# A change to a kernel

A Trainium2 kernel in raw Bass. Each change is traced through the code before it is run; then its result is given, and at the end why.

## The inputs

From the reference program:

~~~python
kernel_name = 'mk_gnn_resnorm_d2_gnn_r32_95b544'
~~~

The reference program's inputs, by name, type and shape:

~~~text
x: float32 [50000, 64]
src: int32 [100000]
dst: int32 [100000]
L0_gnn_gamma: float32 [64]
L0_gnn_beta: float32 [64]
L0_gnn_W1: float32 [128, 128]
L0_gnn_b1: float32 [128]
L0_gnn_W2: float32 [128, 64]
L0_gnn_b2: float32 [64]
L1_gnn_U: float32 [64, 64]
L1_gnn_V: float32 [64, 64]
~~~

## The kernel

This version passes the check below. Parts that the changes do not touch are left out, as marked.

~~~python
import concourse.bass as bass
from concourse import mybir
from contextlib import ExitStack
F32 = mybir.dt.float32
BF16 = mybir.dt.bfloat16
I32 = mybir.dt.int32
ALU = mybir.AluOpType
ACT = mybir.ActivationFunctionType
AX = mybir.AxisListType
N = 50000
E = 100000
C = 64
HID = 128
P = 128
EPS = 1e-5
S = 4
GE = S * P
U = 4
G = U * -(-E // (U * GE))
T = G * S
EP = G * GE
IDX_COLS = T + U * S
MW = P // 2 + 1
D = 4
DM = D * P
# ... lines 26 to 31 stand in the diff
XRC = XR // XC
XB = 6
# ... lines 34 to 39 stand in the diff
               gamma, beta, W1, b1, W2, b2, U_t, V_t, out):
    y_dram = nc.dram_tensor("y_dram", [MP, 2 * C], F32, kind="Internal").ap()
    mask_dram = nc.dram_tensor("mask_dram", [2, EP], BF16, kind="Internal").ap()
    ctx = ExitStack()
    with ctx:
        def sb(name, shape, dt=F32):
            return ctx.enter_context(nc.sbuf_tensor(name, shape, dt))
        def sem(name):
            return ctx.enter_context(nc.semaphore(name))
        agg = sb("agg", [P, MP])
        ident = sb("ident", [P, P])
# ... lines 51 to 64 left out
        wh = sb("wh", [P, HID])
        w2 = sb("w2", [HID, C])
        b1c = sb("b1c", [P, 1])
        b1f = sb("b1f", [P, 1])
        b2c = sb("b2c", [P, 1])
        gam = sb("gam", [P, 1])
        bet = sb("bet", [P, 1])
        bdu = sb("bdu", [P, P])
        bdv = sb("bdv", [P, P])
        statrow = sb("statrow", [P, 2, 2, C])
# ... lines 75 to 81 stand in the diff
        masks = [sb(f"masks{u}", [P, GE], BF16) for u in range(U)]
        hid = [sb(f"hid{i}", [P, GE]) for i in range(2)]
# ... lines 84 to 108 stand in the diff
        s_pool = sem("pool_constants")
        s_const = sem("dve_constants")
# ... lines 111 to 124 left out
        s_idx = [sem(f"idx_loaded{h}") for h in range(2)]
        s_gather = [sem(f"gathered{u}") for u in range(U)]
# ... lines 127 to 130 left out
        s_xs = sem("xs_copied")
        s_xd = sem("xd_scanned")
        s_h = sem("hidden_product")
        s_relu = sem("hidden_ready")
        s_m = sem("message_product")
        s_ms = sem("max_scanned")
# ... lines 137 to 140 left out
        s_add = sem("windows_added")
        s_idx1 = [sem(f"idx1_loaded{h}") for h in range(2)]
        s_gather1 = [sem(f"gathered1_{u}") for u in range(U)]
        s_hot1 = sem("onehot1_ready")
        s_sel1 = sem("windows1_ready")
# ... lines 146 to 168 stand in the diff
        y_nodes = y_dram.rearrange("(k p j) c -> k p (j c)", p=P, j=D)
        out_nodes = out.rearrange("(m r) c -> m (r c)", r=2).rearrange("(k p j) c -> k p (j c)", p=P, j=D)
        y_rows = y_dram.rearrange("m (r c) -> (m r) c", r=2)
        x_stat = x[0:XR * P, :].rearrange("(p n) c -> p (n c)", p=P)
        xs_view = agg[:, 0:XR * C]
        x_tail = agg[0:XT, XR * C:XR * C + C]
# ... lines 175 to 177 left out
        def _(sp):
            for h in range(2):
                sp.dma_start(idx[h][:, :], src_cols[:, 2 * S * h:2 * S * (h + 1)]).then_inc(s_idx[h], 16)
# ... lines 181 to 184 left out
            sp.wait_ge(s_maskrows, 32)
            def load_masks(g, u, reuse):
                if reuse:
                    sp.wait_ge(s_ms, g - U + 1)
                for row, lo in ((1, 0), (0, C)):
                    sp.dma_start(masks[u][lo:lo + C, :],
                                 mask_dram[row:row + 1, bass.ds(g * GE, GE)].to_broadcast([C, GE])
                                 ).then_inc(s_mask[u], 16)
            def load_idx(it, h, gathered, loaded):
                for u in (2 * h, 2 * h + 1):
                    sp.wait_ge(gathered[u], it * S * 16 + S * 16)
                sp.dma_start(idx[h][:, :],
                             src_cols[:, bass.ds(it * (U * S) + (U * S + 2 * S * h), 2 * S)]).then_inc(loaded[h], 16)
            def body0(it, reuse):
                for h in range(2):
# ... lines 200 to 252 stand in the diff
                if u % 2 == 0:
                    pool.wait_ge(loaded[h], it * 16 + 16)
                pool.sem_inc(s_clear, 1)
                for s in range(S):
                    col = (u % 2) * S + s
                    pool.indirect_dma_start(out=xx[u][:, s, 0:C], out_offset=None, in_=table,
                                            in_offset=bass.IndirectOffsetOnAxis(ap=idx[h][:, col:col + 1], axis=0),
                                            ).then_inc(gathered[u], 16)
            for u in range(U):
                gather_group(0, u, x, s_idx, s_gather)
            with pool.Fori(1, G // U) as it:
# ... lines 264 to 297 stand in the diff
                gather_group(0, u, y_rows, s_idx1, s_gather1)
            with pool.Fori(1, G // U) as it:
# ... lines 300 to 306 stand in the diff
                act.dma_start(dst[:, :], s_).then_inc(s_edges, 16)
            act.dma_start(mb[:, :], dst_low.to_broadcast([P, T])).then_inc(s_edges, 16)
# ... lines 309 to 313 left out
            act.dma_start(w2[:, :], W2).then_inc(s_weights, 16)
            act.dma_start(b1c[:, :], b1).then_inc(s_weights, 16)
            for lo in (0, C):
# ... lines 317 to 323 stand in the diff
            act.wait_ge(s_tab, 3)
            act.dma_start(mask_dram[0:1, :].rearrange("a (p n) -> (a p) n", p=P), carry_row[:, :]
# ... lines 326 to 328 left out
            for c in range(XC):
                act.wait_ge(s_cen, c + 1)
                v = xs_view[:, c * XRC * C:(c + 1) * XRC * C]
                act.activation(v, v, ACT.Square).then_inc(s_sq, 1)
            act.wait_ge(s_cen, XC + 1)
            act.activation(x_tail, x_tail, ACT.Square).then_inc(s_sq, 1)
            act.wait_ge(s_st, 6)
            act.activation(cols[:, 2:3], cols[:, 1:2], ACT.Sqrt, bias=epsc[:, :]).then_inc(s_std, 1)
            def mark(g, it, u, reuse):
                act.wait_ge(s_gather[u], it * (S * 16) + S * 16)
                if reuse:
                    act.wait_ge(s_t, g - U + 1)
                for s in range(S):
                    last = act.activation(xx[u][:, s, C:2 * C], xx[u][:, s, 0:C], ACT.Copy,
                                          scale=first[:, bass.ds(g * S + s, 1)])
                last.then_inc(s_pre, 1)
            def step(g, it, u, stages, reuse):
                if 1 in stages:
                    a, ua = g - 1, (u - 1) % U
# ... lines 348 to 360 stand in the diff
                    if reuse:
                        act.wait_ge(s_sel, d)
                    act.copy(mrow[:, :, :], ps_bt[:, :, 0:C]).then_inc(s_btc, 1)
                if 0 in stages:
                    mark(g, it, u, reuse)
            act.wait_ge(s_tab, 6)
            mark(0, 0, 0, False)
# ... lines 368 to 418 stand in the diff
            dve.tensor_tensor(carry_row[:, :], drow[:, :], dprow, ALU.is_equal).then_inc(s_tab, 1)
            dve.wait_ge(s_tab, 1)
            dve.tensor_scalar(reset_row[:, :], carry_row[:, :], 1.0, BIG, ALU.subtract, ALU.mult
# ... lines 422 to 427 left out
            dve.tensor_tensor(first[:, :], dcol[:, :], dprev[:, :], ALU.not_equal).then_inc(s_tab, 1)
            dve.wait_ge(s_tab, 5)
            dve.tensor_tensor(rel[:, :], dcol[:, :], mb2[:, :], ALU.subtract).then_inc(s_tab, 1)
            dve.tensor_tensor(rel_end[:, :], dcol[:, :], dnext[:, :], ALU.is_equal).then_inc(s_tab, 1)
            dve.wait_ge(s_tab, 8)
            dve.scalar_tensor_tensor(out=rel_end[:, :], in0=rel_end[:, :], scalar=-1000.0, in1=rel[:, :],
                                     op0=ALU.mult, op1=ALU.add).then_inc(s_tab, 1)
# ... lines 435 to 481 left out
            def add_windows(g, ps, ready, added):
                starts = window_starts(g)
                dve.wait_ge(ready, g + 1)
                for s in range(S):
                    w = agg[:, bass.ds(starts[s], MW)]
                    if s:
                        dve.wait_ge(added, g * S + s)
                    dve.tensor_tensor(w, w, ps[:, s, :], ALU.add).then_inc(added, 1)
# ... lines 490 to 494 left out
            def step(g, it, u, stages, reuse, first_a=False, first_b=False, first_d=False):
                if 1 in stages:
                    a, ua = g - 1, (u - 1) % U
                    ita = it if u else it - 1
                    dve.wait_ge(s_t, a + 1)
                    dve.wait_ge(s_mask[ua], ita * 32 + 32)
                    if reuse:
                        dve.wait_ge(s_h, a - U + 2)
# ... lines 503 to 509 stand in the diff
                    if reuse:
                        dve.wait_ge(s_sel, d)
                    build_onehot(d, 0, rel_end, s_hot)
                if 2 in stages:
                    b, i = g - 2, u % 2
                    dve.wait_ge(s_m, b + 1)
                    if reuse:
                        dve.wait_ge(s_bt, b - 1)
# ... lines 518 to 524 stand in the diff
                        dve.wait_ge(s_add, d * S)
# ... lines 526 to 577 stand in the diff
                        dve.wait_ge(s_sel1, g - 1)
                    build_onehot(g, u % 2, rel, s_hot1)
# ... lines 580 to 597 stand in the diff
                    ready(c)
                    v = xs_view[:, c * XRC * C:(c + 1) * XRC * C]
                    pe.matmul(ps[:, 0:w], ones[:, :], v[:, 0:w], start=(c == 0), stop=False)
                    with pe.Fori(1, XN) as n:
                        pe.matmul(ps[:, 0:w], ones[:, :], xs_view[:, bass.ds(n * w + c * XRC * C, w)],
                                  start=False, stop=False)
                ready(XC)
                pe.matmul(ps[:, 0:C], ones[0:XT, :], x_tail, start=False, stop=True).then_inc(done, 1)
            sum_rows(ps_sum, lambda c: pe.wait_ge(s_xl[c], 16), s_sum)
            sum_rows(ps_ssq, lambda c: pe.wait_ge(s_sq, c + 1), s_ssq)
            pe.wait_ge(s_st, 5)
            for q in range(2):
                last = pe.matmul(ps_cols[:, q:q + 1], statrow[0:1, q, :, :].rearrange("p a c -> p (a c)"),
                                 ones[0:1, 0:1], start=True, stop=True)
            last.then_inc(s_colp, 1)
            pe.wait_ge(s_st, 12)
            pe.matmul(ps_cols[:, 2:3], wa[C:P, :], cols[C:P, 6:7], start=True, stop=True).then_inc(s_bias, 1)
            pe.wait_ge(s_wready, 1)
            def step(g, u, stages, reuse, it=None):
                if 1 in stages:
# ... lines 618 to 635 stand in the diff
                    pe.wait_ge(s_ms, d + 1)
                    if reuse:
                        pe.wait_ge(s_btc, d)
                    for s in range(S):
                        last = pe.transpose(ps_bt[:, s, :], runmax[j][:, s * P:(s + 1) * P], ident[:, :])
                    last.then_inc(s_bt, 1)
# ... lines 642 to 649 stand in the diff
                    if reuse:
                        pe.wait_ge(s_add, d * S)
                    windows(lambda s: mrow[:, s, :], onehot[0], ps_sel, s_sel)
            def windows(rows, hot, ps, done):
                for s in range(S):
                    for r in range(2):
# ... lines 656 to 719 stand in the diff
    from concourse.bass_utils import run_bass_kernel_spmd
    def padded(a, before, count, fill):
        full = np.concatenate([np.full((1,), fill, a.dtype), a, np.full((count + 2 - a.shape[0],), fill, a.dtype)])
        return full[1 - before:1 - before + count]
# ... lines 724 to 756 left out
~~~

## The check

Each version is built for the chip and then run in the instruction-level simulator with its race detector on. The run must end, and the outputs must be finite and agree with the reference within bounds. A version can fail by a data race, a semaphore race, a deadlock, NaN or inf, wrong values, a read of memory that it has not written, or a refusal by the build. The simulator fills memory that was never written with NaN and refuses most reads of bytes that still belong to an earlier tile.

## Change 1, to the kernel above

~~~diff
--- before.py
+++ after.py
@@ -26,6 +26,14 @@
 K = -(-(N // 2) // DM)
 MP = K * DM
 NP = 2 * MP
+NEED = -(-(E - N + N - (K - 1) * 2 * DM + 2 * MW) // P)
+NEED_STEP = 2 * DM // P
+BODY_NODES = U * GE // (2 * DM)
+NODES_FROM = -(-(NEED + S) // (U * S))
+BODIES = G // U
+NODES_HEAD = 3
+Q_IN = BODY_NODES * (BODIES - NODES_FROM)
+assert BODY_NODES == 2 and NEED + NEED_STEP * (K - 1) <= T
 XR = N // P
 XT = N - XR * P
 XC = 5
@@ -34,6 +42,8 @@
 XN = XRC // XB
 assert XC * XRC == XR and XB * XN == XRC
 BIG = 3.0e38
+def live(g):
+    return not isinstance(g, int) or 0 <= g < K
 def reused(g):
     return not isinstance(g, int) or g >= 2
 def gnn_kernel(nc, x, src_cols, dst_cols, dst_prev_cols, dst_next_cols, dst_rows, dst_prev_rows, dst_low,
@@ -75,7 +85,6 @@
         cols = sb("cols", [P, 8])
         epsc = sb("epsc", [P, 1])
         zero = sb("zero", [P, 1])
-        half = sb("half", [P, 2 * D])
         idx = [sb(f"idx{h}", [P, 2 * S], I32) for h in range(2)]
         xx = [sb(f"xx{u}", [P, S, 2 * C]) for u in range(U)]
         xsxd = [sb(f"xsxd{u}", [P, GE]) for u in range(U)]
@@ -84,25 +93,25 @@
         runmax = [sb(f"runmax{i}", [P, GE]) for i in range(2)]
         mrow = sb("mrow", [P, S, C])
         onehot = [sb(f"onehot{i}", [P, S, 2 * MW]) for i in range(2)]
-        xt = [hid[i] for i in range(2)] + [sb(f"xt{i}", [P, DM]) for i in range(2)]
-        act_t = [xsxd[i] for i in range(2)]
-        y_t = [xsxd[2 + i] for i in range(2)]
-        cen = [sb(f"cen{i}", [P, DM]) for i in range(2)]
-        sq = [sb(f"sq{i}", [P, DM]) for i in range(2)]
+        cmat = sb("cmat", [P, P])
+        xt = [sb(f"xt{i}", [P, DM]) for i in range(2)]
+        in_t = [sb(f"in_t{i}", [P, DM]) for i in range(2)]
+        act_t = [sb(f"act_t{i}", [P, DM]) for i in range(2)]
+        sq = sb("sq", [P, DM])
         res = [sb(f"res{i}", [P, DM]) for i in range(2)]
-        ssum = sb("ssum", [P, 2, 2 * D])
-        nmean = sb("nmean", [P, 2, 2 * D])
         ssq = sb("ssq", [P, 2, 2 * D])
-        var = sb("var", [P, 2, 2 * D])
-        rstd = sb("rstd", [P, 2, 2 * D])
+        std = sb("std", [P, 2, 2 * D])
+        rstd = sb("rstd", [P, 2 * D])
         bank = [ctx.enter_context(nc.psum_tensor(f"bank{i}", [P, 512], F32)) for i in range(8)]
-        ps_xt = bank[0:2]
-        ps_h = bank[2:4]
-        ps_m = bank[4:6]
-        ps_bt = bank[6][:, :].rearrange("p (s c) -> p s c", s=S)
-        ps_sel = bank[7][:, 0:S * MW].rearrange("p (s m) -> p s m", s=S)
-        iota_p = bank[7][:, 320:320 + 2 * MW]
-        ps_sum, ps_ssq, ps_mean, ps_cols = bank[2], bank[3], bank[4][:, 0:C], bank[5]
+        ps_xt, ps_h, ps_m = bank[0], bank[1], bank[2]
+        ps_bt = bank[3][:, :].rearrange("p (s c) -> p s c", s=S)
+        ps_sel = bank[4][:, 0:S * MW].rearrange("p (s m) -> p s m", s=S)
+        iota_p = bank[4][:, 320:320 + 2 * MW]
+        ps_in = bank[5]
+        ps_cen = bank[6:8]
+        ps_sum, ps_ssq, ps_mean, ps_cols = bank[0], bank[1], bank[2][:, 0:C], bank[3]
+        ps_win = [b[:, 0:S * MW].rearrange("p (s m) -> p s m", s=S) for b in bank[0:2]]
+        ps_uv = bank[2]
         s_xl = [sem(f"x_loaded{c}") for c in range(XC + 1)]
         s_edges = sem("edge_tables_loaded")
         s_weights = sem("weights_loaded")
@@ -146,23 +155,30 @@
         s_add1 = sem("windows1_added")
         class NodeSems:
             def __init__(self, tag):
-                self.loaded = [sem(f"{tag}_rows_loaded{i}") for i in range(4)]
-                self.y_t = sem(f"{tag}_rows_transposed")
-                self.y_c = sem(f"{tag}_rows_transposed_copied")
-                self.z = sem(f"{tag}_uv_product")
+                self.loaded = [sem(f"{tag}_rows_loaded{i}") for i in range(2)]
+                self.t = sem(f"{tag}_rows_transposed")
+                self.copy = sem(f"{tag}_rows_copied")
+                self.uv = sem(f"{tag}_uv_product")
                 self.act = sem(f"{tag}_relu")
-                self.zero = sem(f"{tag}_agg_cleared")
-                self.back = sem(f"{tag}_transposed")
-                self.v = sem(f"{tag}_residual")
-                self.sum = sem(f"{tag}_sum")
-                self.nm = sem(f"{tag}_negmean")
                 self.cen = sem(f"{tag}_centred")
                 self.sq = sem(f"{tag}_squared")
                 self.ssq = sem(f"{tag}_squares_summed")
-                self.var = sem(f"{tag}_variance")
+                self.std = sem(f"{tag}_std")
                 self.rstd = sem(f"{tag}_rstd")
                 self.res = sem(f"{tag}_normed")
+                self.clear = sem(f"{tag}_agg_cleared")
                 self.stored = [sem(f"{tag}_stored{i}") for i in range(2)]
+        class Step:
+            def __init__(self, h, j):
+                self.h, self.j = h, j
+            def group(self, back):
+                return self.h * 2 + (self.j - back)
+            def slot(self, back):
+                return (self.j - back) % 2
+            def turns(self, back):
+                return self.h + (self.j - back) // 2
+        def node_steps_after(lag):
+            return [Step(q // 2, q % 2) for q in range(Q_IN, K + 3 + lag)]
         n0, n1 = NodeSems("n0"), NodeSems("n1")
         x_flat = x.rearrange("(m r) c -> m (r c)", r=2)
         x_nodes = x_flat.rearrange("(k p j) c -> k p (j c)", p=P, j=D)
@@ -200,53 +216,79 @@
                     for u in (2 * h, 2 * h + 1):
                         load_masks(it * U + u, u, reuse)
                     load_idx(it, h, s_gather, s_idx)
-            body0(0, False)
-            with sp.Fori(1, G // U) as it:
-                body0(it, True)
-            def node_pass(ns, src, dst, lag):
-                def step(k, u, load, reuse, store):
-                    if load:
-                        if reuse:
-                            sp.wait_ge(ns.v, k - 3)
-                        sp.dma_start(xt[u][:, :], src[bass.ds(k, 1), :, :].rearrange("k p c -> (k p) c")
-                                     ).then_inc(ns.loaded[u], 16)
-                    if store:
-                        sp.wait_ge(ns.res, k - lag - 1)
-                        sp.dma_start(dst[bass.ds(k - (lag + 2), 1), :, :].rearrange("k p c -> (k p) c"),
-                                     res[(u - lag) % 2][:, :]).then_inc(ns.stored[(u - lag) % 2], 16)
-                for k in range(U):
-                    step(k, k, True, False, k - lag - 2 >= 0)
-                with sp.Fori(1, K // U) as it:
-                    for u in range(U):
-                        step(it * U + u, u, True, True, True)
-                for k in range(K // U * U, K + lag + 2):
-                    step(k, k % U, k < K, True, True)
+            def node_step(q, ns, src, dst, lag):
+                if live(q.group(-1)):
+                    if reused(q.group(-1)):
+                        sp.wait_ge(ns.t, q.group(0))
+                    node_load(q.group(-1), q.slot(-1), ns, src)
+                if live(q.group(lag + 3)):
+                    sp.wait_ge(ns.res, q.group(lag + 2))
+                    sp.dma_start(dst[bass.ds(q.group(lag + 3) * -1 + (K - 1), 1), :, :].rearrange("k p c -> (k p) c"),
+                                 res[q.slot(lag + 3)][:, :]).then_inc(ns.stored[q.slot(lag + 3)], 16)
+            def node_load(g, i, ns, src):
+                sp.dma_start(xt[i][:, :], src[bass.ds(g * -1 + (K - 1), 1), :, :].rearrange("k p c -> (k p) c")
+                             ).then_inc(ns.loaded[i], 16)
+            def all_stored(ns):
                 for i in range(2):
                     sp.wait_ge(ns.stored[i], 16 * ((K + 1 - i) // 2))
-            sp.wait_ge(s_m, G)
-            node_pass(n0, x_nodes, y_nodes, 0)
+            def nodes0(h, j):
+                node_step(Step(h, j), n0, x_nodes, y_nodes, 0)
+            def nodes1(h, j):
+                node_step(Step(h, j), n1, y_nodes, out_nodes, 1)
+            def no_nodes(h, j):
+                pass
+            def body0(it, reuse, nodes):
+                for h in range(2):
+                    for u in (2 * h, 2 * h + 1):
+                        load_masks(it * U + u, u, reuse)
+                    load_idx(it, h, s_gather, s_idx)
+                    nodes(it - NODES_FROM, h)
+            body0(0, False, no_nodes)
+            with sp.Fori(1, NODES_FROM) as it:
+                body0(it, True, no_nodes)
+            node_load(0, 0, n0, x_nodes)
+            for it in range(NODES_FROM, NODES_FROM + NODES_HEAD):
+                body0(it, True, nodes0)
+            with sp.Fori(NODES_FROM + NODES_HEAD, BODIES) as it:
+                body0(it, True, nodes0)
+            for q in node_steps_after(0):
+                node_step(q, n0, x_nodes, y_nodes, 0)
+            all_stored(n0)
             for h in range(2):
                 sp.dma_start(idx[h][:, :], src_cols[:, 2 * S * h:2 * S * (h + 1)]).then_inc(s_idx1[h], 16)
-            for h in range(2):
-                load_idx(0, h, s_gather1, s_idx1)
-            with sp.Fori(1, G // U) as it:
+            node_load(0, 0, n1, y_nodes)
+            def body1(it, nodes):
                 for h in range(2):
                     load_idx(it, h, s_gather1, s_idx1)
-            node_pass(n1, y_nodes, out_nodes, 1)
+                    nodes(it - NODES_FROM, h)
+            body1(0, no_nodes)
+            with sp.Fori(1, NODES_FROM) as it:
+                body1(it, no_nodes)
+            for it in range(NODES_FROM, NODES_FROM + NODES_HEAD):
+                body1(it, nodes1)
+            with sp.Fori(NODES_FROM + NODES_HEAD, BODIES) as it:
+                body1(it, nodes1)
+            for q in node_steps_after(1):
+                node_step(q, n1, y_nodes, out_nodes, 1)
+            all_stored(n1)
             for h in range(2):
-                sp.wait_ge(s_idx[h], 16 * (G // U + 1))
-                sp.wait_ge(s_idx1[h], 16 * (G // U + 1))
+                sp.wait_ge(s_idx[h], 16 * (BODIES + 1))
+                sp.wait_ge(s_idx1[h], 16 * (BODIES + 1))
         @block.gpsimd
         def _(pool):
             pool.memset(ident[:, :], 0.0).then_inc(s_pool, 1)
             pool.memset(ones[:, :], 1.0).then_inc(s_pool, 1)
-            pool.memset(half[:, :], -0.5).then_inc(s_pool, 1)
             pool.memset(zero[:, :], 0.0).then_inc(s_pool, 1)
             pool.memset(bdu[:, :], 0.0).then_inc(s_pool, 1)
             pool.memset(bdv[:, :], 0.0).then_inc(s_pool, 1)
             pool.iota(iota_i[:, :], pattern=[[1, 2], [2, MW]], base=0, channel_multiplier=0).then_inc(s_pool, 1)
-            pool.wait_ge(s_pool, 7)
+            for lo in (0, C):
+                pool.memset(cmat[lo:lo + C, lo:lo + C], -1.0 / C).then_inc(s_pool, 1)
+                pool.memset(cmat[lo:lo + C, C - lo:P - lo], 0.0).then_inc(s_pool, 1)
+            pool.wait_ge(s_pool, 10)
             pool.affine_select(out=ident[:, :], in_=ident[:, :], compare_op=ALU.not_equal, fill=1.0,
+                               base=0, pattern=[[-1, P]], channel_multiplier=1).then_inc(s_pool, 1)
+            pool.affine_select(out=cmat[:, :], in_=cmat[:, :], compare_op=ALU.not_equal, fill=1.0 - 1.0 / C,
                                base=0, pattern=[[-1, P]], channel_multiplier=1).then_inc(s_pool, 1)
             def gather_group(it, u, table, loaded, gathered):
                 h = u // 2
@@ -264,34 +306,6 @@
                 for u in range(U):
                     pool.wait_ge(s_t, it * U + (u - U + 1))
                     gather_group(it, u, x, s_idx, s_gather)
-            def node_pass(ns, lag, clear):
-                def step(k, u, do_clear, norm, reuse):
-                    if do_clear:
-                        pool.wait_ge(ns.act, k + 1)
-                        pool.tensor_copy(agg[:, bass.ds(k * DM, DM)], zero[:, :].to_broadcast([P, DM])
-                                         ).then_inc(ns.zero, 1)
-                    if norm:
-                        i = (u - lag) % 2
-                        pool.wait_ge(ns.var, k - lag - 1)
-                        pool.tensor_tensor(rstd[:, i, :], var[:, i, :], half[:, :], ALU.pow).then_inc(ns.rstd, 1)
-                        pool.wait_ge(ns.rstd, k - lag - 1)
-                        if reuse is not None:
-                            pool.wait_ge(ns.stored[i], reuse)
-                        pool.tensor_tensor(res[i][:, :].rearrange("p (r c) -> p r c", c=C),
-                                           cen[i][:, :].rearrange("p (r c) -> p r c", c=C),
-                                           rstd[:, i, :].unsqueeze(2).to_broadcast([P, 2 * D, C]),
-                                           ALU.mult).then_inc(ns.res, 1)
-                def before(q):
-                    return 16 * (q // 2) if q >= 2 else None
-                for k in range(2 * U):
-                    step(k, k % U, clear, k - lag - 2 >= 0, before(k - lag - 2))
-                with pool.Fori(2, K // U) as it:
-                    for u in range(U):
-                        q = u - lag - 2
-                        step(it * U + u, u, clear, True, it * (16 * U // 2) + 16 * (q // 2))
-                for k in range(K // U * U, K + lag + 2):
-                    step(k, k % U, clear and k < K, True, before(k - lag - 2))
-            node_pass(n0, 0, True)
             for i in range(2):
                 pool.wait_ge(n0.stored[i], 16 * ((K + 1 - i) // 2))
             for u in range(U):
@@ -300,7 +314,6 @@
                 for u in range(U):
                     pool.wait_ge(s_sel1, it * U + (u - U + 1))
                     gather_group(it, u, y_rows, s_idx1, s_gather1)
-            node_pass(n1, 1, False)
         @block.scalar
         def _(act):
             for dst, s_ in ((dcol, dst_cols), (dprev, dst_prev_cols), (dnext, dst_next_cols)):
@@ -317,7 +330,7 @@
                 act.dma_start(b2c[lo:lo + C, :], b2).then_inc(s_weights, 16)
                 act.dma_start(gam[lo:lo + C, :], gamma).then_inc(s_weights, 16)
                 act.dma_start(bet[lo:lo + C, :], beta).then_inc(s_weights, 16)
-            act.wait_ge(s_pool, 8)
+            act.wait_ge(s_pool, 12)
             for lo in (0, C):
                 act.dma_start(bdu[lo:lo + C, lo:lo + C], U_t).then_inc(s_wu, 16)
                 act.dma_start(bdv[lo:lo + C, lo:lo + C], V_t).then_inc(s_wu, 16)
@@ -348,13 +361,13 @@
                     act.wait_ge(s_t, a + 1)
                     if reuse:
                         act.wait_ge(s_h, a - U + 2)
-                    act.copy(xsxd[ua][0:C, :], ps_xt[ua % 2][0:C, :]).then_inc(s_xs, 1)
+                    act.copy(xsxd[ua][0:C, :], ps_xt[0:C, :]).then_inc(s_xs, 1)
                 if 2 in stages:
                     b, i = g - 2, u % 2
                     act.wait_ge(s_h, b + 1)
                     if reuse:
                         act.wait_ge(s_m, b - 1)
-                    act.activation(hid[i][:, :], ps_h[i][:, :], ACT.Relu, bias=b1f[:, :]).then_inc(s_relu, 1)
+                    act.activation(hid[i][:, :], ps_h[:, :], ACT.Relu, bias=b1f[:, :]).then_inc(s_relu, 1)
                 if 3 in stages:
                     d = g - 3
                     act.wait_ge(s_bt, d + 1)
@@ -368,51 +381,69 @@
             act.wait_ge(s_wready, 1)
             for g in range(1, U):
                 step(g, 0, g, [q for q in range(4) if g >= q], False)
-            with act.Fori(1, G // U) as it:
+            def node_step(q, ns, lag):
+                back = lag + 1
+                if live(q.group(back + 1)):
+                    act.wait_ge(ns.ssq, q.group(back))
+                    i = q.slot(back + 1)
+                    if reused(q.group(back + 1)):
+                        act.wait_ge(ns.rstd, q.group(back + 2))
+                    act.activation(std[:, i, :], ssq[:, i, :], ACT.Sqrt, bias=epsc[:, :], scale=1.0 / C
+                                   ).then_inc(ns.std, 1)
+                if live(q.group(lag)):
+                    r, i = q.group(lag), q.slot(lag)
+                    if reused(r):
+                        act.wait_ge(ns.cen, q.group(lag + 1))
+                    if lag:
+                        act.wait_ge(ns.uv, q.group(lag - 1))
+                        act.activation(act_t[i][:, :], ps_uv[:, :], ACT.Relu).then_inc(ns.act, 1)
+                    else:
+                        act.wait_ge(s_add, r * NEED_STEP + NEED)
+                        act.activation(act_t[i][:, :], agg[:, bass.ds(r * -DM + (K - 1) * DM, DM)], ACT.Relu,
+                                       bias=b2c[:, :]).then_inc(ns.act, 1)
+                if live(q.group(0)):
+                    act.wait_ge(ns.t, q.group(-1))
+                    if reused(q.group(0)):
+                        act.wait_ge(ns.cen, q.group(1))
+                    act.copy(in_t[q.slot(0)][:, :], ps_in[:, :]).then_inc(ns.copy, 1)
+                if live(q.group(back)):
+                    act.wait_ge(ns.cen, q.group(back - 1))
+                    if not isinstance(q.h, int) or q.group(back) >= 1:
+                        act.wait_ge(ns.ssq, q.group(back))
+                    act.activation(sq[:, :], ps_cen[q.slot(back)][:, :], ACT.Square).then_inc(ns.sq, 1)
+            def body0(it, nodes):
                 for u in range(U):
                     step(it * U + u, it, u, range(4), True)
+                    if u % 2:
+                        nodes(it - NODES_FROM, u // 2)
+            def nodes0(h, j):
+                node_step(Step(h, j), n0, 0)
+            def nodes1(h, j):
+                node_step(Step(h, j), n1, 1)
+            with act.Fori(1, NODES_FROM) as it:
+                body0(it, lambda h, j: None)
+            for it in range(NODES_FROM, NODES_FROM + NODES_HEAD):
+                body0(it, nodes0)
+            with act.Fori(NODES_FROM + NODES_HEAD, BODIES) as it:
+                body0(it, nodes0)
             for g in range(G, last0):
                 step(g, None, g % U, [q for q in range(1, 4) if g - q < G], True)
-            def node_pass(ns, lag):
-                def step(k, u, ycopy, relu, square):
-                    if ycopy:
-                        act.wait_ge(ns.y_t, k + 1)
-                        if reused(k):
-                            act.wait_ge(ns.z, k - 1)
-                        act.copy(y_t[u % 2][:, :], ps_h[u % 2][:, :]).then_inc(ns.y_c, 1)
-                    if relu:
-                        r, i = k - lag, (u - lag) % 2
-                        if reused(r):
-                            act.wait_ge(ns.back, r - 1)
-                        if lag == 0:
-                            act.activation(act_t[i][:, :], agg[:, bass.ds(r * DM, DM)], ACT.Relu,
-                                           bias=b2c[:, :]).then_inc(ns.act, 1)
-                        else:
-                            act.wait_ge(ns.z, r + 1)
-                            act.activation(act_t[i][:, :], ps_m[i][:, :], ACT.Relu).then_inc(ns.act, 1)
-                    if square:
-                        q, i = k - lag - 1, (u - lag - 1) % 2
-                        act.wait_ge(ns.cen, q + 1)
-                        if reused(q):
-                            act.wait_ge(ns.ssq, q - 1)
-                        act.activation(sq[i][:, :], cen[i][:, :], ACT.Square).then_inc(ns.sq, 1)
-                for k in range(U):
-                    step(k, k, lag == 1, k >= lag, k >= lag + 1)
-                with act.Fori(1, K // U) as it:
-                    for u in range(U):
-                        step(it * U + u, u, lag == 1, True, True)
-                for k in range(K // U * U, K + lag + 2):
-                    step(k, k % U, lag == 1 and k < K, k - lag < K, k - lag - 1 < K)
-            act.wait_ge(s_add, T)
-            node_pass(n0, 0)
-            act.wait_ge(s_add1, T)
-            node_pass(n1, 1)
+            for q in node_steps_after(0):
+                node_step(q, n0, 0)
+            for it in range(NODES_FROM, NODES_FROM + NODES_HEAD):
+                for j in range(2):
+                    nodes1(it - NODES_FROM, j)
+            with act.Fori(NODES_FROM + NODES_HEAD, BODIES) as it:
+                for j in range(2):
+                    nodes1(it - NODES_FROM, j)
+            for q in node_steps_after(1):
+                node_step(q, n1, 1)
         @block.vector
         def _(dve):
             dve.memset(epsc[:, :], EPS).then_inc(s_const, 1)
             for t in runmax:
                 dve.memset(t[C:P, :], 0.0).then_inc(s_const, 1)
-            dve.wait_ge(s_pool, 8)
+            dve.wait_ge(s_pool, 12)
             dve.tensor_copy(iota_p, iota_i[:, :]).then_inc(s_const, 1)
             dve.wait_ge(s_edges, 96)
             drow, dprow = mb2, first[:, :].bitcast(I32)
@@ -503,7 +534,7 @@
                     if not first_a:
                         dve.wait_ge(s_xd, a)
                     dve.tensor_tensor_scan(
-                        xsxd[ua][C:P, :], masks[ua][C:P, :], ps_xt[ua % 2][C:P, :],
+                        xsxd[ua][C:P, :], masks[ua][C:P, :], ps_xt[C:P, :],
                         0.0 if first_a else xsxd[(ua - 1) % U][C:P, GE - 1:GE], ALU.mult, ALU.add).then_inc(s_xd, 1)
                 if 3 in stages:
                     d = g - 3
@@ -518,7 +549,7 @@
                     if not first_b:
                         dve.wait_ge(s_ms, b)
                     dve.tensor_tensor_scan(
-                        runmax[i][0:C, :], masks[(u - 2) % U][0:C, :], ps_m[i][0:C, :],
+                        runmax[i][0:C, :], masks[(u - 2) % U][0:C, :], ps_m[0:C, :],
                         0.0 if first_b else runmax[1 - i][0:C, GE - 1:GE], ALU.add, ALU.max).then_inc(s_ms, 1)
                 if 3 in stages:
                     if not first_d:
@@ -526,52 +557,54 @@
                     add_windows(d, ps_sel, s_sel, s_add)
             for g in range(1, U):
                 step(g, 0, g, [q for q in range(1, 4) if g >= q], False, g == 1, g == 2, g == 3)
-            with dve.Fori(1, G // U) as it:
+            def node_step(q, ns, lag, clear):
+                back = lag + 1
+                if live(q.group(back + 1)):
+                    i = q.slot(back + 1)
+                    dve.wait_ge(ns.std, q.group(back))
+                    if not isinstance(q.h, int) or q.group(back + 1) >= 1:
+                        dve.wait_ge(ns.res, q.group(back + 1))
+                    dve.reciprocal(rstd[:, :], std[:, i, :]).then_inc(ns.rstd, 1)
+                    dve.wait_ge(ns.rstd, q.group(back))
+                    if reused(q.group(back + 1)):
+                        dve.wait_ge(ns.stored[i], q.turns(back + 1) * 16)
+                    dve.tensor_tensor(res[i][:, :].rearrange("p (r c) -> p r c", c=C),
+                                      ps_cen[i][:, :].rearrange("p (r c) -> p r c", c=C),
+                                      rstd[:, :].unsqueeze(2).to_broadcast([P, 2 * D, C]), ALU.mult
+                                      ).then_inc(ns.res, 1)
+                if live(q.group(back)):
+                    i = q.slot(back)
+                    dve.wait_ge(ns.sq, q.group(back - 1))
+                    if reused(q.group(back)):
+                        dve.wait_ge(ns.std, q.group(back + 1))
+                    dve.tensor_reduce(ssq[:, i, :], sq[:, :].rearrange("p (r c) -> p r c", c=C), AX.X, ALU.add
+                                      ).then_inc(ns.ssq, 1)
+                if clear and live(q.group(1)):
+                    dve.wait_ge(ns.act, q.group(0))
+                    dve.tensor_copy(agg[:, bass.ds(q.group(1) * -DM + (K - 1) * DM, DM)],
+                                    zero[:, :].to_broadcast([P, DM])).then_inc(ns.clear, 1)
+            def nodes0(h, j):
+                node_step(Step(h, j), n0, 0, True)
+            def nodes1(h, j):
+                node_step(Step(h, j), n1, 1, False)
+            def no_nodes(h, j):
+                pass
+            def body0(it, nodes):
                 for u in range(U):
                     step(it * U + u, it, u, range(1, 4), True)
+                    if u % 2:
+                        nodes(it - NODES_FROM, u // 2)
+            with dve.Fori(1, NODES_FROM) as it:
+                body0(it, no_nodes)
+            for it in range(NODES_FROM, NODES_FROM + NODES_HEAD):
+                body0(it, nodes0)
+            with dve.Fori(NODES_FROM + NODES_HEAD, BODIES) as it:
+                body0(it, nodes0)
             for g in range(G, last0):
                 step(g, g // U, g % U, [q for q in range(1, 4) if g - q < G], True)
-            def node_pass(ns, lag):
-                def step(k, u, it, norm, squares):
-                    if norm:
-                        r, i = k - lag, (u - lag) % 2
-                        ux = (u - lag) % U
-                        itx = it if u >= lag else it - 1
-                        pt = ps_xt[i][:, :]
-                        rows = pt.rearrange("p (r c) -> p r c", c=C)
-                        dve.wait_ge(ns.back, r + 1)
-                        dve.wait_ge(ns.loaded[ux], itx * 16 + 16)
-                        dve.tensor_tensor(pt, pt, xt[ux][:, :], ALU.add).then_inc(ns.v, 1)
-                        dve.wait_ge(ns.v, r + 1)
-                        dve.tensor_reduce(ssum[:, i, :], rows, AX.X, ALU.add).then_inc(ns.sum, 1)
-                        dve.wait_ge(ns.sum, r + 1)
-                        dve.tensor_scalar(nmean[:, i, :], ssum[:, i, :], 1.0 / C, None, ALU.mult).then_inc(ns.nm, 1)
-                        dve.wait_ge(ns.nm, r + 1)
-                        if reused(r):
-                            dve.wait_ge(ns.res, r - 1)
-                            dve.wait_ge(ns.sq, r - 1)
-                        dve.tensor_tensor(cen[i][:, :].rearrange("p (r c) -> p r c", c=C), rows,
-                                          nmean[:, i, :].unsqueeze(2).to_broadcast([P, 2 * D, C]),
-                                          ALU.subtract).then_inc(ns.cen, 1)
-                    if squares:
-                        q, i = k - lag - 1, (u - lag - 1) % 2
-                        dve.wait_ge(ns.sq, q + 1)
-                        dve.tensor_reduce(ssq[:, i, :], sq[i][:, :].rearrange("p (r c) -> p r c", c=C), AX.X,
-                                          ALU.add).then_inc(ns.ssq, 1)
-                        dve.wait_ge(ns.ssq, q + 1)
-                        if reused(q):
-                            dve.wait_ge(ns.rstd, q - 1)
-                        dve.tensor_scalar(var[:, i, :], ssq[:, i, :], 1.0 / C, EPS, ALU.mult, ALU.add
-                                          ).then_inc(ns.var, 1)
-                for k in range(U):
-                    step(k, k, 0, k >= lag, k >= lag + 1)
-                with dve.Fori(1, K // U) as it:
-                    for u in range(U):
-                        step(it * U + u, u, it, True, True)
-                for k in range(K // U * U, K + lag + 1):
-                    step(k, k % U, k // U, k - lag < K, k - lag - 1 < K)
-            node_pass(n0, 0)
-            dve.wait_ge(n0.zero, K)
+            for q in node_steps_after(0):
+                node_step(q, n0, 0, True)
+            dve.wait_ge(n0.clear, K)
             def step1(g, u, build, add, reuse, first_add=False):
                 if build:
                     if reuse:
@@ -580,18 +613,26 @@
                 if add:
                     if not first_add:
                         dve.wait_ge(s_add1, (g - 1) * S)
-                    ps = ps_xt[(u - 1) % 2][:, 0:S * MW].rearrange("p (s m) -> p s m", s=S)
-                    add_windows(g - 1, ps, s_sel1, s_add1)
+                    add_windows(g - 1, ps_win[(u - 1) % 2], s_sel1, s_add1)
+            def body1(it, nodes):
+                for u in range(U):
+                    step1(it * U + u, u, True, True, True)
+                    if u % 2:
+                        nodes(it - NODES_FROM, u // 2)
             for g in range(U):
                 step1(g, g, True, g >= 1, g >= 2, g == 1)
-            with dve.Fori(1, G // U) as it:
-                for u in range(U):
-                    step1(it * U + u, u, True, True, True)
+            with dve.Fori(1, NODES_FROM) as it:
+                body1(it, no_nodes)
+            for it in range(NODES_FROM, NODES_FROM + NODES_HEAD):
+                body1(it, nodes1)
+            with dve.Fori(NODES_FROM + NODES_HEAD, BODIES) as it:
+                body1(it, nodes1)
             step1(G, 0, False, True, True)
-            node_pass(n1, 1)
+            for q in node_steps_after(1):
+                node_step(q, n1, 1, False)
         @block.tensor
         def _(pe):
-            pe.wait_ge(s_pool, 8)
+            pe.wait_ge(s_pool, 12)
             def sum_rows(ps, ready, done):
                 w = XB * C
                 for c in range(XC):
@@ -618,18 +659,18 @@
                     a, ua = g - 1, (u - 1) % U
                     pe.wait_ge(s_pre, a + 1)
                     if reuse:
-                        pe.wait_ge(s_xs, a - 1)
-                        pe.wait_ge(s_xd, a - 1)
+                        pe.wait_ge(s_xs, a)
+                        pe.wait_ge(s_xd, a)
                     for s in range(S):
-                        last = pe.transpose(ps_xt[ua % 2][:, s * P:(s + 1) * P], xx[ua][:, s, :], ident[:, :])
+                        last = pe.transpose(ps_xt[:, s * P:(s + 1) * P], xx[ua][:, s, :], ident[:, :])
                     last.then_inc(s_t, 1)
                 if 2 in stages:
                     b, i = g - 2, u % 2
                     pe.wait_ge(s_xs, b + 1)
                     pe.wait_ge(s_xd, b + 1)
                     if reuse:
-                        pe.wait_ge(s_relu, b - 1)
-                    pe.matmul(ps_h[i][:, :], wh[:, :], xsxd[(u - 2) % U][:, :], start=True, stop=True
+                        pe.wait_ge(s_relu, b)
+                    pe.matmul(ps_h[:, :], wh[:, :], xsxd[(u - 2) % U][:, :], start=True, stop=True
                               ).then_inc(s_h, 1)
                 if 3 in stages:
                     d, j = g - 3, (u - 3) % 2
@@ -642,8 +683,8 @@
                 if 2 in stages:
                     pe.wait_ge(s_relu, b + 1)
                     if reuse:
-                        pe.wait_ge(s_ms, b - 1)
-                    pe.matmul(ps_m[i][0:C, :], w2[:, :], hid[i][:, :], start=True, stop=True).then_inc(s_m, 1)
+                        pe.wait_ge(s_ms, b)
+                    pe.matmul(ps_m[0:C, :], w2[:, :], hid[i][:, :], start=True, stop=True).then_inc(s_m, 1)
                 if 3 in stages:
                     pe.wait_ge(s_btc, d + 1)
                     pe.wait_ge(s_hot, d + 1)
@@ -656,64 +697,83 @@
                         last = pe.matmul(ps[r * C:(r + 1) * C, s, :], rows(s), hot[:, s, r * MW:(r + 1) * MW],
                                          start=True, stop=True)
                 last.then_inc(done, 1)
-            for g in range(1, U):
-                step(g, g, [q for q in range(1, 4) if g >= q], False)
-            with pe.Fori(1, G // U) as it:
+            def node_step(q, ns, lag):
+                if live(q.group(lag + 1)):
+                    e, i = q.group(lag + 1), q.slot(lag + 1)
+                    pe.wait_ge(ns.copy, q.group(lag))
+                    pe.wait_ge(ns.act, q.group(lag))
+                    if reused(e):
+                        pe.wait_ge(ns.res, q.group(lag + 2))
+                    for j in range(D):
+                        a = (act_t[i][:, :].rearrange("q (j p) -> q j p", j=D) if lag else
+                             act_t[i][:, :].rearrange("q (p j) -> q j p", j=D))[:, j, :]
+                        dst = ps_cen[i][:, j * P:(j + 1) * P]
+                        pe.matmul(dst, a, cmat[:, :], start=True, stop=False)
+                        last = pe.matmul(dst, in_t[i][:, j * P:(j + 1) * P], cmat[:, :], start=False, stop=True)
+                    last.then_inc(ns.cen, 1)
+                if lag and live(q.group(1)):
+                    r, i = q.group(1), q.slot(1)
+                    pe.wait_ge(ns.copy, q.group(0))
+                    pe.wait_ge(s_add1, r * NEED_STEP + NEED)
+                    if not isinstance(r, int) or r >= 1:
+                        pe.wait_ge(ns.act, r)
+                    pe.matmul(ps_uv[:, :], bdu[:, :], in_t[i][:, :], start=True, stop=False)
+                    pe.matmul(ps_uv[:, :].rearrange("q (j p) -> q j p", j=D), bdv[:, :],
+                              agg[:, bass.ds(r * -DM + (K - 1) * DM, DM)].rearrange("q (p j) -> q j p", j=D),
+                              start=False, stop=True).then_inc(ns.uv, 1)
+                if live(q.group(0)):
+                    i = q.slot(0)
+                    pe.wait_ge(ns.loaded[i], q.turns(0) * 16 + 16)
+                    if not isinstance(q.h, int) or q.group(0) >= 1:
+                        pe.wait_ge(ns.copy, q.group(0))
+                    for j in range(D):
+                        last = pe.transpose(ps_in[:, j * P:(j + 1) * P], xt[i][:, j * P:(j + 1) * P], ident[:, :])
+                    last.then_inc(ns.t, 1)
+            def nodes0(h, j):
+                node_step(Step(h, j), n0, 0)
+            def nodes1(h, j):
+                node_step(Step(h, j), n1, 1)
+            def no_nodes(h, j):
+                pass
+            def body0(it, nodes):
                 for u in range(U):
                     step(it * U + u, u, range(1, 4), True)
+                    if u % 2 == 0:
+                        nodes(it - NODES_FROM, u // 2)
+            for g in range(1, U):
+                step(g, g, [q for q in range(1, 4) if g >= q], g >= 2)
+            with pe.Fori(1, NODES_FROM) as it:
+                body0(it, no_nodes)
+            for it in range(NODES_FROM, NODES_FROM + NODES_HEAD):
+                body0(it, nodes0)
+            with pe.Fori(NODES_FROM + NODES_HEAD, BODIES) as it:
+                body0(it, nodes0)
             for g in range(G, last0):
                 step(g, g % U, [q for q in range(1, 4) if g - q < G], True)
-            def node_pass(ns, lag):
-                def step(k, u, it, front, back):
-                    if front:
-                        pe.wait_ge(ns.loaded[u], it * 16 + 16)
-                        if reused(k):
-                            pe.wait_ge(ns.y_c, k - 1)
-                        for j in range(D):
-                            last = pe.transpose(ps_h[u % 2][:, j * P:(j + 1) * P], xt[u][:, j * P:(j + 1) * P],
-                                                ident[:, :])
-                        last.then_inc(ns.y_t, 1)
-                    if back:
-                        r, i = k - lag, (u - lag) % 2
-                        if lag:
-                            pe.wait_ge(ns.y_c, r + 1)
-                            if reused(r):
-                                pe.wait_ge(ns.act, r - 1)
-                            pe.matmul(ps_m[i][:, :], bdu[:, :], y_t[i][:, :], start=True, stop=False)
-                            pe.matmul(ps_m[i][:, :].rearrange("q (j p) -> q j p", j=D), bdv[:, :],
-                                      agg[:, bass.ds(r * DM, DM)].rearrange("q (p j) -> q j p", j=D),
-                                      start=False, stop=True).then_inc(ns.z, 1)
-                        pe.wait_ge(ns.act, r + 1)
-                        if reused(r):
-                            pe.wait_ge(ns.cen, r - 1)
-                        for j in range(D):
-                            col = (act_t[i][:, :].rearrange("q (j p) -> q j p", j=D) if lag else
-                                   act_t[i][:, :].rearrange("q (p j) -> q j p", j=D))[:, j, :]
-                            last = pe.transpose(ps_xt[i][:, j * P:(j + 1) * P], col, ident[:, :])
-                        last.then_inc(ns.back, 1)
-                for k in range(U):
-                    step(k, k, 0, lag == 1, k >= lag)
-                with pe.Fori(1, K // U) as it:
-                    for u in range(U):
-                        step(it * U + u, u, it, lag == 1, True)
-                for k in range(K // U * U, K + lag):
-                    step(k, k % U, k // U, lag == 1 and k < K, True)
-            node_pass(n0, 0)
+            for q in node_steps_after(0):
+                node_step(q, n0, 0)
             def step1(g, u, it, reuse):
                 pe.wait_ge(s_gather1[u], it * (S * 16) + S * 16)
                 pe.wait_ge(s_hot1, g + 1)
                 if reuse:
                     pe.wait_ge(s_add1, (g - 1) * S)
-                ps = ps_xt[u % 2][:, 0:S * MW].rearrange("p (s m) -> p s m", s=S)
-                windows(lambda s: xx[u][:, s, 0:C], onehot[u % 2], ps, s_sel1)
+                windows(lambda s: xx[u][:, s, 0:C], onehot[u % 2], ps_win[u % 2], s_sel1)
+            def body1(it, nodes):
+                for u in range(U):
+                    step1(it * U + u, u, it, True)
+                    if u % 2 == 0:
+                        nodes(it - NODES_FROM, u // 2)
             for g in range(U):
                 step1(g, g, 0, g >= 2)
-            with pe.Fori(1, G // U) as it:
-                for u in range(U):
-                    step1(it * U + u, u, it, True)
+            with pe.Fori(1, NODES_FROM) as it:
+                body1(it, no_nodes)
             pe.wait_ge(s_wu, 64)
-            pe.wait_ge(s_add1, T)
-            node_pass(n1, 1)
+            for it in range(NODES_FROM, NODES_FROM + NODES_HEAD):
+                body1(it, nodes1)
+            with pe.Fori(NODES_FROM + NODES_HEAD, BODIES) as it:
+                body1(it, nodes1)
+            for q in node_steps_after(1):
+                node_step(q, n1, 1)
 def kernel(x, src, dst, L0_gnn_gamma, L0_gnn_beta, L0_gnn_W1, L0_gnn_b1, L0_gnn_W2, L0_gnn_b2, L1_gnn_U, L1_gnn_V):
     import numpy as np
     import concourse.bacc as bacc
~~~

### Trace

1. Hunks in order.
- Constants `NEED`, `NEED_STEP`, `NODES_FROM`, `Q_IN`, and the helper `live`.
- `half` removed. New `cmat`, `xt[2]`, `in_t[2]`, `act_t[2]`, one `sq`, `std`, one `rstd`.
- PSUM: `ps_xt/h/m` single banks 0/1/2, `ps_bt` 3, `ps_sel` 4, `ps_in` 5, `ps_cen` 6–7, `ps_win` 0–1, `ps_uv` 2.
- New node semaphores and class `Step`.
- SP: node loads and stores move into the edge loops, groups taken from `K-1` down.
- Pool: builds `cmat`, loses both node passes. The `s_pool` waits of ACT, DVE and PE go 8→12, Pool's own 7→10.
- ACT, DVE, PE: `node_step` inside the edge loops. PE reuse waits are tightened by one.

2. Numbers. G=196, T=784, BODIES=49, K=49. NEED=ceil(50978/128)=399, NEED_STEP=8, NODES_FROM=ceil(403/16)=26, Q_IN=46. The assertion gives 399+384=783≤784. Head covers q=0..5, the loop q=6..45, the tail q=46..51 (52 for lag 1). In the loop the extreme groups are `group(3)`=3, `group(4)`=2 and `group(-1)`=46, so the unconditional `live` and `reused` are true there.

3. Pool constants. Five memsets, iota and four `cmat` memsets make 10; `pool.wait_ge(s_pool, 10)` precedes both selects, which end at 12. `C - lo:P - lo` gives 64:128 and 0:64, so `cmat` is fully written. It holds I−1/64 per block, which centres each 64-channel row.

4. Single banks. Is a bank rewritten under its reader? At step g, PE waits `s_xs`, `s_xd` ≥ a, `s_relu` ≥ b and `s_ms` ≥ b, meaning the previous group is fully read. All four come from step g−1, so there is no cycle. The prologue passes `g >= 2`: at g=2 the second transpose waits for 1 and 1. ACT reads partitions 0:64 and DVE 64:128 of bank 0, different quadrants, which the Trainium skill's "PSUM — Partial Sum Buffer" states run clean. The statistics now sit in banks 0–3; PE waits `s_wready` first, and the line that raises it is left out.

5. Node buffers, group e.
- `xt`: load e waits `t` ≥ e−1, so group e−2 is transposed. PE waits `turns*16+16`, one DMA in flight per slot.
- `ps_in`: transpose e waits `copy` ≥ e.
- `in_t`, `act_t`: the write waits `cen` ≥ e−1. With lag 1 the `uv` matmul on `in_t` of e−2 precedes that `cen`, and matmuls complete in program order.
- `ps_cen`: PE waits `res` ≥ e−1. The DVE read follows `std` ← `ssq` ← `sq`, so ACT's Square has left the bank.
- `sq` waits `ssq` ≥ e; `ssq` waits `std` ≥ e−1; `std` waits `rstd` ≥ e−1; `rstd` waits `res` ≥ e.
- `res`: `turns` gives h−1 for lag 0; for lag 1, j=0, group 2h−3 gives h−2. Both equal e//2.
- `ps_uv`: waits `act` ≥ r.
Every slot has its closing line.

6. Accumulation in `ps_cen`. Each j opens with `start=True`, clearing the bank's bits but not its data, and closes before the next j opens. Earlier columns get no further matmul, so their sums stand. Output partition is p, columns are (j, r, c), matching the `res` layout. The DVE multiply has one PSUM input.

7. Deadlock, phase 0. PE runs node step q after edge 4it or 4it+2; ACT and DVE run it one edge later. PE q needs `copy`, `act` ≥ q and `res` ≥ q−2, all from step q−1. ACT q needs `ssq` ≥ q−1 (DVE q−1) and `t`, `cen` from PE q. DVE q needs ACT q. At q=0, ACT stands after g=105 and needs `s_add` ≥ 399, reached at DVE step 102. At q=1 it needs 407 (step 104) after g=107; both sides gain 16 per body. SP at (it,1) needs `res` from the DVE step after edge 4it+1, whose mask 4it SP has already issued. SP at (it,0) follows gathers that need `s_t` ≥ 4it−2. No wait points forward.

8. Deadlock, phase 1. At q=1, r=0, PE needs `s_add1` ≥ 399 after waiting for 420 at g=106. DVE node q sits after step 4it+1; PE 4it+2 needs `s_hot1` from DVE 4it+2, which follows that node step, and the node step needs nothing of PE past PE q. `n0.clear` reaches 49 at q=49, meeting `wait_ge(n0.clear, K)`. The chain runs through.

9. Phase change and removed waits. `sp.wait_ge(s_m, G)` guarded `xt` aliased on `hid`; that alias is gone. The first n1 load follows `all_stored(n0)`, and PE's n1 work hangs on that load, so `xt`, `in_t`, `ps_cen` and `res` are free. `ps_win` writes follow `s_gather1`, which follows the n0 stores; PE has itself waited on the last `s_xs`, `s_xd`, `s_relu` and `s_ms`.

10. The last add. Does r=48 race with tile 783, since it waits for 783 of 784? At q=48 ACT first waits `ssq` ≥ 47, raised in DVE node step 47, which stands after the DVE edge tail in a strict FIFO queue, with `sq` round trips through ACT between. The clear of that group waits `act` ≥ 49. With lag 1, PE at q=49 waits `res` ≥ 46, from DVE step 48, after `step1(G, ...)`. This order rests on the chain, not on the count.

11. Early read of `agg`. `act.wait_ge(s_add, r * NEED_STEP + NEED)` replaces the wait for T. It reads columns from 24576 at r=0. If edges run by falling destination and every node has an edge, at most 100000−49152=50848 edges reach that group. The 130 margin covers a window of MW=65 pairs that starts below and overhangs, and 399 tiles hold 51072 edges. Each later group adds 1024 nodes, or 8 tiles. A 65-pair window per 128 edges already presumes dense destinations. With rising order the top group would be read unfinished. The edge order and `window_starts` are in lines left out; no printed line contradicts the formula.

12. Space and operands. Nine 2 KiB node tiles replace eight, plus 512 B for `cmat`; the total cannot be formed. Node semaphores fall from 20 to 15 per set. Pool touches no PSUM. On negative factors in `bass.ds` offsets the Trainium skill does not say.

13. Weighing. No certain fault follows from the printed lines. The riskiest new access is the early `agg` read, closed by `act.wait_ge(s_add, r * NEED_STEP + NEED)` and `pe.wait_ge(s_add1, r * NEED_STEP + NEED)` under the falling edge order that the formula encodes. If that order fails, a data race is likeliest; a build refusal ranks below it. The forecast is a pass.

Verdict before the run: it passes the check (chance of passing: 64 in 100).

### Result

The version failed with a data race.

~~~text
RaceCondition: Serialization hazard (Pool instruction with Q7 core 4 writing SBUF partitions 64-79 then Pool instruction with Q7 core 0 writing SBUF partitions 64-79): the earlier instruction is Pool instruction #11 and engine Pool is only synchronized with Pool instructions through #4 when the current instruction issues; two Q7 cores both reading, or both writing, the same 16 SBUF partitions at the same time can corrupt data and hang the Pool engine (seen on trn2 hardware). Make the Pool engine wait for the earlier instruction's completion before it issues the current one.
Earlier instruction:
I-574 :  PL Iota out=[dt.int32@iota_i_set:[[130, 128], [1, 130]]] pattern=[[1, 2], [2, 65]] base=0 channel_multiplier=0  update:S[pool_constants]++1
Current instruction:
I-577 :  PL Memset out=[dt.float32@cmat_set+8256:[[128, 64], [1, 64]]] mode=Const constant=3162505216  update:S[pool_constants]++1
~~~

## Trying a fix

The message names Pool instruction #11, the `Iota` on `iota_i`, as the earlier one. It starts at partition 0, so Q7 core 4 writes 64-79. The current `Memset` is `pool.memset(cmat[lo:lo + C, lo:lo + C], -1.0 / C)` at `lo = C`. Its 64 partitions start at 64, so core 0 writes 64-79. Core 0 can reach it while core 4 is still in the `Iota`, since Pool order does not join the cores and Pool is synchronized only through #4. Change 1 brought these offset memsets before `pool.wait_ge(s_pool, 10)`. A repair must make Pool wait for all six full-height instructions before the offset ones: five memsets and the iota, count 6. One wait after the iota covers them all. The `lo = 0` memsets touch only partitions 0-63, and both selects already follow the wait for 10.

~~~diff
--- before.py
+++ after.py
@@ -283,4 +283,5 @@
             pool.memset(bdv[:, :], 0.0).then_inc(s_pool, 1)
             pool.iota(iota_i[:, :], pattern=[[1, 2], [2, MW]], base=0, channel_multiplier=0).then_inc(s_pool, 1)
+            pool.wait_ge(s_pool, 6)
             for lo in (0, C):
                 pool.memset(cmat[lo:lo + C, lo:lo + C], -1.0 / C).then_inc(s_pool, 1)
~~~

The wait counts exactly the six increments before it, and every `cmat` increment follows it, so it neither races nor blocks. The totals 10 and 12 stay. The two offset memsets use the same cores on the same partitions and write different columns, 64:128 and 0:64, so they need nothing between them. The remaining risk is a fault this early stop hid, above all the early `agg` reads, which rest on the falling edge order in left-out lines. The node semaphore chains close on paper, so a pass is likelier. Chance of passing: 77 in 100.

The patched version passed the check.

The pass confirms the cause and the cure: Pool's wait for 6 completions stands before every `cmat` fill. The patched version was not run on a chip. Change 1 stays whole. The two `lo = 0` fills also wait, though they need no order against the constants. The cause's "must make Pool wait for all six" is too strong: filling the offset blocks on another engine would also remove the hazard. No other printed Pool line needs mending.

## Why change 1 failed

The message itself gives the deciding rule: two Q7 cores must not both read, or both write, the same 16 partitions at once, even in different tensors. In the passing kernel every printed Pool constant starts at partition 0 and spans 128, so each partition keeps one core and this rule needs no wait.

The message reports corruption and hangs seen on trn2. This kernel on a chip is not run.

The trace in hindsight. Step 3 stopped short: "Five memsets, iota and four `cmat` memsets make 10; `pool.wait_ge(s_pool, 10)` precedes both selects". The counts are right, but the step never asked which Q7 core writes which partitions for neighbouring Pool instructions.

The printed code showed the sign. `cmat[lo:lo + C, ...]` with `lo = C` is the first printed Pool compute operand that starts at partition 64, and nothing waits between it and the iota. Of Pool's hazards, step 12 looked only at PSUM.

Step 12 also miscounts: node semaphores fall from 21 to 15 per set, not from 20. Step 13 is false where it says "No certain fault follows from the printed lines": the printed iota and offset memsets give the hazard. It named the early `agg` read as the riskiest access. The patched version keeps those waits and passes the simulator, which settles nothing about the chip.

To carry over. The Q7 cores are counted from the operand's start partition. When a change puts Pool compute instructions whose operands start at different partitions near each other, look for partitions that two different cores both read or both write, even in different tensors. Where there are any, check that Pool waits for the earlier instruction's completion before it issues the later one.
